# A change to a kernel

A Trainium2 kernel in raw Bass. Each change is traced through the code before it is run; then its result is given, and at the end why.

## The inputs

From the reference program:

~~~python
kernel_name = 'mk_decoder_preln_d1_seqx_r4_682b52'
~~~

The reference program's inputs, by name, type and shape:

~~~text
x: float32 [8, 512, 256]
ctx_1024: float32 [8, 64, 256]
mask_BxSxS2_if1: int32 [8, 512, 64]
L0_attn_w_qkv: float32 [768, 256]
L0_attn_w_out: float32 [256, 256]
L0_xattn_Wq: float32 [256, 256]
L0_xattn_bq: float32 [256]
L0_xattn_Wk: float32 [256, 256]
L0_xattn_bk: float32 [256]
L0_xattn_Wv: float32 [256, 256]
L0_xattn_bv: float32 [256]
L0_xattn_Wo: float32 [256, 256]
L0_xattn_bo: float32 [256]
L0_ffn_Wqkv: float32 [768, 256]
L0_ffn_bqkv: float32 [768]
L0_ffn_Wo: float32 [256, 256]
L0_ffn_bo: float32 [256]
L0_ffn_g1: float32 [256]
L0_ffn_be1: float32 [256]
L0_ffn_g2: float32 [256]
L0_ffn_be2: float32 [256]
L0_ffn_Wg: float32 [8, 256]
L0_ffn_W1: float32 [8, 256, 1024]
L0_ffn_b1: float32 [8, 1024]
L0_ffn_W2: float32 [8, 1024, 256]
L0_ffn_b2: float32 [8, 256]
~~~

## The kernel

This version passes the check below. Parts that the changes do not touch are left out, as marked.

~~~python
from contextlib import ExitStack
from itertools import islice
import concourse.bass as bass
from concourse import mybir
F32 = mybir.dt.float32
BF16 = mybir.dt.bfloat16
I32 = mybir.dt.int32
U32 = mybir.dt.uint32
ALU = mybir.AluOpType
ACT = mybir.ActivationFunctionType
AX = mybir.AxisListType
P = 128
B, S, D = 8, 512, 256
KD = D // P
TILES = S // P
HEADS, HD = 16, 16
WINDOW, PREFIX = 128, 16
CTX = 64
PAIRS = HEADS // 2
# ... lines 20 to 22 left out
STACKS = ((0, 0, 3), (3, 1, 2), (5, 2, 1))
EPS = 1e-5
QK_SCALE = HD ** -0.5
GROUP = 4
GROUPS = HEADS // GROUP
# ... lines 28 to 33 left out
        self.sem = ctx.enter_context(nc.semaphore(name))
        self.per, self.ahead = per, ahead
    def count(self, n, k):
        return n * self.per + (k + self.ahead)
# ... lines 38 to 41 left out
def wait_apart(eng, passed, sem, value):
    eng.wait_ge(sem, value)
    eng.sem_inc(passed.sem, 1)
# ... lines 45 to 55 left out
def layernorm_apply(nc, dve, x, out, moments, rstd, sig_rstd, sig_done, n):
    dve.wait_ge(sig_rstd.sem, sig_rstd.count(n, 1))
    for c in range(TILES):
        nc.vector.tensor_scalar(out[:, c, :], x[:, c, :], moments[:, c, 0:1], rstd[:, c:c + 1],
# ... lines 60 to 75 stand in the diff
HALF_FILLS = len(WINDOW_ORDER) // 2
WINDOW_ORDER[-2:-2] = [(2, 8), (3, 8)]
PROJECTIONS = ("q0", "k0", "q1", "k1")
def attention_program(nc, t, mem, later_loads):
    ctx = ExitStack()
    with ctx:
# ... lines 82 to 99 left out
        w_o2 = sb("w_o2", [P, KD, D])
# ... lines 101 to 129 left out
        shiftT = sb("shiftT", [P, S], BF16)
        shift2, shiftT2 = shift, shiftT
# ... lines 132 to 138 left out
        oT2 = sb("oT2", [P, KD, S])
        xT2 = oT2
        x1 = sb("x1", [P, TILES, D])
# ... lines 142 to 144 left out
        ctxT = sb("ctxT", [P, KD, 2, CTX])
        k2_parts = sb("k2_parts", [P, 3, KD, CTX], BF16)
        k2_rest = sb("k2_rest", [P, KD, CTX])
        k2_rows = sb("k2_rows", [SHIFT_ROWS, HEADS, CTX], BF16)
        v2 = sb("v2", [P, D])
# ... lines 150 to 187 left out
        max_free = signal("max_free", SCORE_MAX, 2 + EARLY_MAX - CROSS_MAX)
# ... lines 189 to 194 left out
        shift2_ready = cross_signal("shift2_ready", 1)
        shiftT2_ready = cross_signal("shiftT2_ready", 1)
        exp_full = signal("exp_full", CROSS_EXP + WINDOW_EXP, -CROSS_EXP)
        exp_done = signal("exp_done", CROSS_EXP + WINDOW_EXP, 2 - CROSS_EXP)
        probs_used = signal("probs_used", CROSS_SUMS + WINDOW_SUMS, 2 - CROSS_SUMS)
        sums_ready = signal("sums_ready", GROUPS)
# ... lines 201 to 204 left out
        oT2_ready = cross_signal("oT2_ready", KD)
        ctxT_ready = signal("ctxT_ready", 1)
        k2_hi = signal("k2_hi", KD)
        k2_left = signal("k2_left", KD)
        k2_mid = signal("k2_mid", 1)
        k2_lo = signal("k2_lo", 1)
        k2_stored = signal("k2_stored", 16 * 3 * KD)
        k2_loaded = signal("k2_loaded", 16 * len(STACKS))
        v2_biased = signal("v2_biased", 1)
        v2_ready = signal("v2_ready", 1)
        mask_ready = cross_signal("mask_ready", 1)
# ... lines 216 to 223 left out
        x1b_ready = cross_signal("x1b_ready", 1)
        x2_ready = cross_signal("x2_ready", 2)
# ... lines 226 to 228 left out
        sp_passed = signal("waits_passed_sync", 0)
# ... lines 230 to 241 left out
        def early_max(n, f):
            lacking = CROSS_MAX if isinstance(n, int) and n == -1 else 0
            return SCORE_MAX - EARLY_MAX + f + lacking
        def window_max(n, f):
# ... lines 246 to 254 stand in the diff
            return order, order.index(name)
        def work_claim(pe, n, name):
# ... lines 257 to 261 left out
            elif order is not FRONT_FILLS:
                pe.wait_ge(*released(n - 1, FILLS[j - 2]))
# ... lines 264 to 276 left out
        with nc.Block() as block:
            @block.sync
            def _(sp):
# ... lines 280 to 314 left out
                def split_front(n, tile):
                    heads = slice(8 * tile, 8 * tile + 8)
                    for part, sig in enumerate((part_hi, part_mid, part_lo)):
                        for side in range(2):
                            sp.wait_ge(sig.sem, sig.next(n, 2 * tile + side + 1))
# ... lines 320 to 326 stand in the diff
                def split_context_queries(n):
                    for tile in range(KD):
                        heads = slice(8 * tile, 8 * tile + 8)
                        for part, sig in enumerate((q2_hi, q2_mid, q2_lo)):
# ... lines 331 to 336 left out
                def stack_shift2(n):
                    sp.wait_ge(shiftT2_ready.sem, shiftT2_ready.count(n, 1))
                    for part in range(2):
                        sp.dma_start(q2_rows[SPLIT_ROWS + part:SPLIT_ROWS + part + 1, :, :],
                                     shiftT2[part * HEADS:(part + 1) * HEADS, :]).then_inc(shift2_stacked.sem, 16)
                def split_context_keys(n):
                    for part, (sig, count) in enumerate(((k2_hi, KD), (k2_mid, 1), (k2_lo, 1))):
                        sp.wait_ge(sig.sem, sig.count(n, count))
                        for tile in range(KD):
                            store_part(t["ctx_k_parts"][part, :, 8 * tile:8 * tile + 8, :], k2_parts[:, part, tile, :], k2_stored)
                    sp.wait_ge(k2_stored.sem, k2_stored.count(n, 16 * 3 * KD))
                    stack_rows(k2_rows[:, :, :], t["ctx_k_parts"], False, k2_loaded)
                def tiles_of(src):
                    return src.rearrange("(c p) d -> p c d", p=P)
                def iteration(n, last):
                    first = isinstance(n, int) and n == 0
                    if not first:
# ... lines 354 to 356 left out
                    if not last:
                        sp.wait_ge(ln_done.sem, ln_done.count(n, TILES))
# ... lines 359 to 365 stand in the diff
                        sp.wait_ge(mask_ready.sem, mask_ready.count(n, 1))
                    sp.dma_start(mask_in[:, :, :], tiles_of(t["mask"][n])).then_inc(mask_loaded.sem, 16)
                    sp.wait_ge(shiftT_ready.sem, shiftT_ready.count(n, 1))
# ... lines 369 to 374 stand in the diff
                    if not first:
                        store_x2(n)
                    if not last:
                        split_front(n, 1)
                def store_x2(n):
                    sp.wait_ge(x2_ready.sem, x2_ready.count(n, 2))
                    sp.dma_start(tiles_of(t["x2"][n - 1]), x1[:, :, :]).then_inc(x2_stored.sem, 16)
                for tile in range(KD):
                    split_front(-1, tile)
# ... lines 384 to 393 left out
                sp.wait_ge(x2_stored.sem, x2_stored.count(B, 16))
            @block.gpsimd
            def _(pool):
# ... lines 397 to 412 left out
                def iteration(n, window=True, cross=True, last=False):
                    if cross:
                        layernorm_rstd(nc, pool, moments2, veps2, eps[:, :], half[:, :], rstd2, ln2_moments, ln2_veps, ln2_rstd, n)
                        pool.wait_ge(ln2_done.sem, ln2_done.count(n, TILES))
                        nc.gpsimd.tensor_tensor(x1[:, :, :], x1[:, :, :],
                                                b_o2[:, :].unsqueeze(1).broadcast_to([P, TILES, D]),
                                                ALU.add).then_inc(x1b_ready.sem, 1)
# ... lines 420 to 425 left out
                    if window:
                        pool.wait_ge(k2_mid.sem, k2_mid.count(n, 1))
# ... lines 428 to 443 left out
            def _(dve):
# ... lines 445 to 448 left out
                def split_rest(n, tiles):
                    for j in tiles:
                        ps = work_take(dve, n, PROJECTIONS[j])
                        dve.wait_ge(part_hi.sem, part_hi.next(n, j + 1))
                        nc.vector.scalar_tensor_tensor(rest[:, j, :], ps, QK_SCALE if j % 2 == 0 else 1.0, parts[:, 0, j, :],
                                                       ALU.mult, ALU.subtract).then_inc(part_rest.sem, 1)
# ... lines 455 to 459 left out
                def maximum(n, place, out_of, f):
                    dve.wait_ge(max_full.sem, max_full.count(n, place + 1))
                    out, src = out_of(f, ps_max[:, place % 2, :])
                    nc.vector.tensor_reduce(out, src, AX.X, ALU.max).then_inc(max_free.sem, 1)
# ... lines 464 to 466 left out
                def window_maxima(n, fills):
                    for f in fills:
                        if f >= EARLY_MAX:
                            maximum(n, window_max(n, f), window_fill, f)
                def context_maxima(n):
                    for f in range(CROSS_MAX):
                        maximum(n, cross_max(n, f), context_fill, f)
                    dve.wait_ge(max_free.sem, max_free.count(n, cross_max(n, CROSS_MAX)))
                    shift_parts(n, top2, shift2, shift2_hi, shift2_ready)
# ... lines 476 to 491 left out
                def normalise_heads(n, g):
                    ps = work_take(dve, n, f"s{g}").rearrange("p (c j w) -> p c j w", c=TILES, w=32)
                    k = g + 1 if g < GROUPS - 1 else 0
                    nc.vector.reciprocal(rsum[:, g % 2, :, :, :], ps[:, :, :, HD:HD + 1]).then_inc(sums_recip.sem, 1)
                    dve.wait_ge(sums_recip.sem, sums_recip.count(n, k))
                    cols = slice(GROUP * HD * g, GROUP * HD * (g + 1))
                    nc.vector.tensor_tensor(heads_out[:, :, cols].rearrange("p c (j w) -> p c j w", w=HD), ps[:, :, :, 0:HD],
# ... lines 499 to 505 stand in the diff
                                            ALU.mult).then_inc(oT2_ready.sem, 1)
                def residual(n, names, base, out, sig):
                    for i, name in enumerate(names):
                        ps = work_take(dve, n, name)
                        nc.vector.tensor_tensor(out[:, 2 * i:2 * i + 2, :], ps.rearrange("p (c d) -> p c d", c=2),
                                                base[:, 2 * i:2 * i + 2, :], ALU.add).then_inc(sig.sem, 1)
# ... lines 512 to 516 left out
                def context_key_rest(n):
                    ps = work_take(dve, n, "k2")
                    dve.wait_ge(k2_hi.sem, k2_hi.count(n, KD))
                    for tile in range(KD):
                        nc.vector.scalar_tensor_tensor(k2_rest[:, tile, :], ps[:, tile * CTX:(tile + 1) * CTX],
                                                       b_k2[:, tile:tile + 1], k2_parts[:, 0, tile, :],
                                                       ALU.add, ALU.subtract).then_inc(k2_left.sem, 1)
                def context_values(n):
                    ps = work_take(dve, n, "v2")
                    nc.vector.tensor_tensor(v2[:, :], ps[:, 0:D], b_v2[:, :], ALU.add).then_inc(v2_biased.sem, 1)
                    dve.wait_ge(v2_biased.sem, v2_biased.count(n, 1))
                    nc.vector.tensor_tensor(v2pair[:, :], v2[:, :], ctx_rows[:, :], ALU.mult).then_inc(v2_ready.sem, 1)
                def iteration(n, window=True, cross=True, last=False):
# ... lines 530 to 541 left out
                    if cross:
                        layernorm_apply(nc, dve, x1, xn2, moments2, rstd2, ln2_rstd, ln2_done, n)
                        dve.wait_ge(mask_loaded.sem, mask_loaded.count(n, 0))
                        nc.vector.tensor_scalar(mask_add[:, :, :, :],
                                                mask_in[:, :, :].unsqueeze(2).broadcast_to([P, TILES, 2, CTX]), 0, NEG_MASK,
                                                ALU.is_equal, ALU.mult).then_inc(mask_ready.sem, 1)
# ... lines 548 to 551 left out
                    if window:
                        window_maxima(n, range(BEFORE_Q0, BEFORE_Q1))
                    if cross:
                        context_query_rest(n, 1)
                    if window:
                        window_maxima(n, range(BEFORE_Q1, BEFORE_V1))
# ... lines 558 to 597 stand in the diff
                        if not last:
                            early_maxima(n, range(EARLY_BEFORE_S2, EARLY_MAX))
                dve.wait_ge(consts_set.sem, 7)
                dve.sem_inc(max_free.sem, 2)
# ... lines 602 to 611 left out
            def _(act):
                def copy_out(n, name, sig, pieces):
                    ps = work_take(act, n, name)
                    for out, src in pieces(ps):
                        nc.scalar.activation(out, src, ACT.Copy).then_inc(sig.sem, 1)
                def features(n, k):
                    copy_out(n, f"xT{k}", xT_ready, lambda ps: [(xT[:, k, :], ps)])
                def high_part(n, j):
                    ps = work_take(act, n, PROJECTIONS[j])
                    nc.scalar.activation(parts[:, 0, j, :], ps, ACT.Copy,
                                         scale=QK_SCALE if j % 2 == 0 else 1.0).then_inc(part_hi.sem, 1)
                def middle_part(n, j):
                    act.wait_ge(part_rest.sem, part_rest.next(n, j + 1))
                    nc.scalar.activation(parts[:, 1, j, :], rest[:, j, :], ACT.Copy).then_inc(part_mid.sem, 1)
                def shift_rows(n, name, out, sig):
                    ps = work_take(act, n, name)
                    nc.scalar.activation(out[:, :], ps.bitcast(BF16)[:, 0:S], ACT.Copy).then_inc(sig.sem, 1)
                def exps(n, user, fills):
                    for f, (lo, width) in fills:
                        act.wait_ge(exp_full.sem, exp_full.count(n, f + 1))
                        nc.scalar.activation(probs[:, user % 2, lo:lo + width], ps_exp[:, f % 2, 0:width],
                                             ACT.Exp).then_inc(exp_done.sem, 1)
                def probs_claim(n, user):
# ... lines 635 to 652 stand in the diff
                            copy_out(n, f"oT{k}", oT_ready, lambda ps: [(oT[:, k, :], ps)])
                    if window:
                        values(n, 0)
                    if cross:
                        for k in range(KD):
                            copy_out(n, f"xT2_{k}", xT2_ready, lambda ps: [(xT2[:, k, :], ps)])
                        for tile in range(KD):
                            ps = work_take(act, n, f"q2_{tile}")
                            nc.scalar.activation(q2_parts[:, 0, tile, :], ps, ACT.Identity,
                                                 bias=b_q2s[:, tile:tile + 1]).then_inc(q2_hi.sem, 1)
                            act.wait_ge(q2_left.sem, q2_left.count(n, tile + 1))
# ... lines 664 to 671 stand in the diff
                        ps = work_take(act, n, "k2")
# ... lines 673 to 707 stand in the diff
                    features(-1, k)
                for tile in range(KD):
                    for side in range(2):
                        high_part(-1, 2 * tile + side)
                    for side in range(2):
# ... lines 713 to 720 left out
            def _(pe):
                def features(n, k):
                    ps = work_claim(pe, n, f"xT{k}")
                    pe.wait_ge(ln_done.sem, ln_done.next(n, TILES))
                    for c in range(TILES):
                        mm = nc.tensor.transpose(ps[:, c * P:(c + 1) * P], xn[:, c, k * P:(k + 1) * P], identf[:, :])
                    mm.then_inc(work_full.sem, 1)
                def queries_or_keys(n, j):
# ... lines 729 to 751 left out
                def max_claim(n, f):
                    pe.wait_ge(max_free.sem, max_free.count(n, f - 1))
                    return ps_max[:, f % 2, :]
                def window_scores(n, f, early=False):
# ... lines 756 to 764 left out
                    q0 = c * P
# ... lines 766 to 781 left out
                def shift_transposes(n, name, src, ready):
                    ps = work_claim(pe, n, name)
                    pe.wait_ge(ready.sem, ready.count(n, 1))
                    for c in range(TILES):
                        mm = nc.tensor.transpose(ps.bitcast(BF16)[:, c * P:(c + 1) * P], src[:, c, :], ident[:, :])
                    mm.then_inc(work_full.sem, 1)
                def exp_claim(n, f):
# ... lines 789 to 795 stand in the diff
                            ps = exp_claim(n, f)
                            nc.tensor.matmul(ps[:, 0:mask.shape[-1]], ident[:, :], mask, start=True, stop=False, skip_group_check=True)
                            for i, kt in enumerate(tiles):
                                q0, q1 = kt * P, min(kt + 2, TILES) * P
                                mm = nc.tensor.matmul(ps[:, 256 * i:256 * i + q1 - q0], k_rows[:, h, kt * P:(kt + 1) * P],
                                                      q_rows[:, h, q0:q1], start=False, stop=True, skip_group_check=True)
                            mm.then_inc(exp_full.sem, 1)
# ... lines 803 to 807 left out
                    for j, h in enumerate(group_heads(g)):
                        mm = nc.tensor.matmul(ps[32 * j:32 * j + 32, 0:256], k_rows[:, h, 0:32], q_rows[:, h, 256:512],
                                              start=False, stop=True, skip_group_check=True)
# ... lines 811 to 821 stand in the diff
                    pr = probs[:, g % 2, :]
                    for j, h in enumerate(group_heads(g)):
                        if kt < TILES:
                            q0, q1 = kt * P, min(kt + 2, TILES) * P
                            lhsT = v_ones[:, kt, h, :]
                            rhs = pr[:, HEAD_COLS * j + 256 * kt:HEAD_COLS * j + 256 * kt + q1 - q0]
                        else:
                            q0, q1 = 256, 512
# ... lines 830 to 833 left out
                    if kt == TILES:
                        mm.then_inc(probs_used.sem, 1)
                def sums_transposes(n, g):
                    ps = work_claim(pe, n, f"s{g}")
                    pe.wait_ge(sums_ready.sem, sums_ready.count(n, g + 1 if g < GROUPS - 1 else 0))
                    for c in range(TILES):
                        mm = nc.tensor.transpose(ps[:, c * P:(c + 1) * P], sums[:, g % 2, c * P:(c + 1) * P], identf[:, :])
                    mm.then_inc(work_full.sem, 1)
# ... lines 842 to 848 left out
                def output(n, names, src, w, ready):
# ... lines 850 to 858 left out
                def source_features(n):
                    ps = work_claim(pe, n, "ctxT")
                    pe.wait_ge(ctx_loaded.sem, ctx_loaded.count(n, 32))
# ... lines 862 to 868 stand in the diff
                        for k in range(KD):
                            mm = nc.tensor.matmul(ps[:, tile * CTX:(tile + 1) * CTX], w_k2[:, k, tile * P:(tile + 1) * P],
# ... lines 871 to 876 stand in the diff
                                              start=(k == 0), stop=(k == KD - 1))
# ... lines 878 to 885 left out
                def context_queries(n, tile):
                    pe.wait_ge(xT2_ready.sem, xT2_ready.count(n, KD))
                    ps = work_claim(pe, n, f"q2_{tile}")
                    for k in range(KD):
# ... lines 890 to 900 stand in the diff
                        nc.tensor.matmul(ps.rearrange("p (h k) -> p h k", h=8), ident[:, :],
# ... lines 902 to 907 left out
                        mm.then_inc(max_full.sem, 1)
# ... lines 909 to 915 stand in the diff
                    for odd in range(2):
                        mm = nc.tensor.matmul(ps[CTX * odd:CTX * odd + CTX, :], k2_rows[:, 2 * i + odd, :], q2_rows[:, 2 * i + odd, :],
                                              start=False, stop=True, skip_group_check=True)
                    mm.then_inc(exp_full.sem, 1)
                def context_values(n, tile, side):
                    if side == 0:
# ... lines 922 to 931 stand in the diff
                                              v2pair[:, w] if side == 0 else ctx_rows[:, 0:32],
                                              probs[:, tile, 512 * j:512 * j + 512],
                                              start=True, stop=True, skip_group_check=True)
                    if side == 1:
                        mm.then_inc(probs_used.sem, 1)
                def iteration(n, window=True, cross=True, last=False):
                    def maxima(lo, hi):
                        if window:
                            for f in range(max(lo, EARLY_MAX), hi):
                                window_scores(n, f)
# ... lines 942 to 958 left out
                    maxima(BEFORE_Q0, BEFORE_Q1)
                    if cross:
                        context_queries(n, 1)
                    maxima(BEFORE_Q1, BEFORE_V1)
# ... lines 963 to 1021 stand in the diff
                                sums_transposes(n, 2)
                            for f in islice(early, 2 if j else 0):
                                window_scores(n, f, early=True)
                pe.wait_ge(first_loaded.sem, 16 * (1 + KD))
                pe.sem_inc(probs_used.sem, 2)
# ... lines 1027 to 1076 left out
        elif name in ("b_v", "b_o", "g1", "be1"):
# ... lines 1078 to 1083 left out
def mixing_program(nc, t, mem, consts, keep):
    ctx = ExitStack()
    with ctx:
# ... lines 1087 to 1116 left out
        shiftT = sb("m_shiftT", [P, S], BF16)
# ... lines 1118 to 1126 left out
        first = sb("m_first", [P, TILES])
# ... lines 1128 to 1170 left out
        max_free = signal("m_max_free", TILES, 2)
# ... lines 1172 to 1174 left out
        exp_full = signal("m_exp_full", TILES)
        exp_done = signal("m_exp_done", TILES, 2)
        probs_used = signal("m_probs_used", TILES, 2)
# ... lines 1178 to 1200 left out
        sp_passed = signal("m_waits_passed_sync", 0)
# ... lines 1202 to 1227 left out
        with nc.Block() as block:
# ... lines 1229 to 1321 left out
            def _(dve):
                def ln_statistics(m):
                    dve.wait_ge(x_loaded.sem, x_loaded.count(m, 16 * B))
# ... lines 1325 to 1335 left out
                def maxima(n):
                    for c in range(TILES):
                        dve.wait_ge(max_full.sem, max_full.count(n, c + 1))
                        nc.vector.tensor_reduce(top[:, c, :], ps_max[:, c % 2, :].rearrange("p (h k) -> p h k", h=MH),
                                                AX.X, ALU.max).then_inc(max_free.sem, 1)
# ... lines 1341 to 1506 left out
                def features(n):
                    for k in range(KD):
                        ps = work_claim(pe, n, f"xT{k}")
                        pe.wait_ge(ln_done.sem, ln_done.count(n, TILES))
                        for c in range(TILES):
                            mm = nc.tensor.transpose(ps[:, c * P:(c + 1) * P], xn[:, c, k * P:(k + 1) * P], identf[:, :])
                        mm.then_inc(work_full.sem, 1)
                def queries_or_keys(n, tiles):
                    pe.wait_ge(xT_ready.sem, xT_ready.count(n, KD))
                    for j in tiles:
                        ps = work_claim(pe, n, ("q0", "q1", "k0", "k1")[j])
                        for k in range(KD):
                            mm = nc.tensor.matmul(ps, w_qkv[:, k, j * P:(j + 1) * P], xT[:, k, :],
                                                  start=(k == 0), stop=(k == KD - 1))
                        mm.then_inc(work_full.sem, 1)
# ... lines 1522 to 1544 left out
                def shift_transposes(n):
                    ps = work_claim(pe, n, "shiftT")
                    pe.wait_ge(shift_ready.sem, shift_ready.count(n, 1))
                    for c in range(TILES):
                        mm = nc.tensor.transpose(ps.bitcast(BF16)[:, c * P:(c + 1) * P], shift[:, c, :], ident[:, :])
                    mm.then_inc(work_full.sem, 1)
# ... lines 1551 to 1813 left out
                def features(j, s):
                    act.wait_ge(yT_full.sem, yT_full.count(j, 1))
                    nc.scalar.activation(yT[:, s, :], ps_yT[:, s, 0:KD * P], ACT.Copy).then_inc(yT_ready.sem, 1)
# ... lines 1817 to 1826 left out
                def features(i, u):
                    await_row(pe, i, u)
                    for k in range(KD):
                        mm = nc.tensor.transpose(ps_yT[:, u % 2, k * P:(k + 1) * P], row[:, u % UNROLL, k * P:(k + 1) * P],
                                                 identf[:, :])
                    mm.then_inc(yT_full.sem, 1)
# ... lines 1833 to 1884 left out
    first = np.where(i[None, :] < PREFIX, 0, previous)
# ... lines 1886 to 1944 left out
~~~

## The check

Each version is built for the chip and then run in the instruction-level simulator with its race detector on. The run must end, and the outputs must be finite and agree with the reference within bounds. A version can fail by a data race, a semaphore race, a deadlock, NaN or inf, wrong values, a read of memory that it has not written, or a refusal by the build. The simulator fills memory that was never written with NaN and refuses most reads of bytes that still belong to an earlier tile.

## Change 1, to the kernel above

~~~diff
--- before.py
+++ after.py
@@ -60,16 +60,15 @@
                                 ALU.subtract, ALU.mult).then_inc(sig_done.sem, 1)
 CROSS_FILLS = ["s3", "oT0", "oT1", "out0", "out1", "xT2_0", "xT2_1", "q2_0", "q2_1", "shiftT2", "out2_0", "out2_1"]
 FRONT_FILLS = ["xT0", "xT1", "q0", "k0", "q1", "k1"]
-FILLS = ["s3", "oT0", "oT1", "out0", "out1", "v0", "xT2_0", "xT2_1", "q2_0", "q2_1", "v1", "vg", "shiftT2", "ctxT",
-         "k2", "v2", "shiftT", "xT0", "xT1", "q0", "k0", "out2_0", "out2_1", "q1", "s0", "k1", "s1", "s2"]
+FILLS = ["s3", "oT0", "oT1", "out0", "out1", "v0", "xT2_0", "xT2_1", "q2_0", "q2_1", "v1", "vg", "ctxT", "k2", "shiftT",
+         "shiftT2", "xT0", "xT1", "q0", "k0", "s0", "q1", "s1", "k1", "out2_0", "out2_1", "v2", "s2"]
 FIRST_FILLS = [f for f in FILLS if f not in CROSS_FILLS]
 LAST_FILLS = [f for f in FILLS if f not in FRONT_FILLS]
 CROSS_MAX, WINDOW_MAX = 2 * TILES, 30
 EARLY_MAX = 4
-EARLY_BEFORE_S2 = min(EARLY_MAX, GROUP + 1)
+EARLY_BEFORE_S2 = min(EARLY_MAX, 1)
 SCORE_MAX = CROSS_MAX + WINDOW_MAX
-BEFORE_HEADS, BEFORE_OUTPUT, BEFORE_V0, BEFORE_XT2, BEFORE_Q0, BEFORE_Q1, BEFORE_V1 = 2, 4, 6, 8, 10, 12, 16
-BEFORE_CROSS, BEFORE_SHIFT2 = 24, 26
+BEFORE_HEADS, BEFORE_OUTPUT, BEFORE_V0, BEFORE_XT2, BEFORE_Q0, BEFORE_Q1, BEFORE_V1 = 4, 6, 8, 10, 12, 14, 20
 CROSS_EXP, WINDOW_EXP = PAIRS, 9 * GROUPS
 CROSS_SUMS, WINDOW_SUMS = KD, GROUPS
 WINDOW_ORDER = [(c, j) for half in range(2) for c in range(TILES) for j in range(8) if j // (2 if c == 0 else 4) == half]
@@ -246,9 +245,19 @@
             late = f - EARLY_MAX
             if isinstance(n, int) and n == 0:
                 return CROSS_MAX + late
-            return late if f < BEFORE_CROSS else late + CROSS_MAX
+            return late
         def cross_max(n, f):
-            return (0 if isinstance(n, int) and n == B else BEFORE_CROSS) - EARLY_MAX + f
+            return (0 if isinstance(n, int) and n == B else WINDOW_MAX) - EARLY_MAX + f
+        def exp_window(n, g):
+            first = isinstance(n, int) and n == 0
+            return 9 * g + (CROSS_EXP if first or g >= GROUPS // 2 else 0)
+        def exp_cross(n, i):
+            return i + (0 if isinstance(n, int) and n == B else 9 * GROUPS // 2)
+        def user_window(n, g):
+            first = isinstance(n, int) and n == 0
+            return g + (CROSS_SUMS if first or g >= GROUPS // 2 else 0)
+        def user_cross(n, tile):
+            return tile + (0 if isinstance(n, int) and n == B else GROUPS // 2)
         def work_place(n, name):
             special = {-1: FRONT_FILLS, 0: FIRST_FILLS, B - 1: LAST_FILLS, B: CROSS_FILLS}
             order = special.get(n, FILLS) if isinstance(n, int) else FILLS
@@ -320,7 +329,7 @@
                             store_part(t["qk_parts"][side, part, :, heads, :], parts[:, part, 2 * tile + side, :],
                                        qk_stored[tile])
                     if not (isinstance(n, int) and n == -1):
-                        wait_apart(sp, sp_passed, exp_full.sem, exp_full.count(n, CROSS_EXP + WINDOW_EXP // KD * (tile + 1)))
+                        wait_apart(sp, sp_passed, exp_full.sem, exp_full.count(n, exp_window(n, GROUPS // KD * (tile + 1) - 1) + 9))
                     sp.wait_ge(qk_stored[tile].sem, qk_stored[tile].next(n, 16 * 6))
                     stack_rows(q_rows[:, heads, :], t["qk_parts"][0, :, :, heads, :], True, rows_loaded[tile])
                     stack_rows(k_rows[:, heads, :], t["qk_parts"][1, :, :, heads, :], False, rows_loaded[tile])
@@ -359,7 +368,6 @@
                         load_x(n + 1)
                     if not first:
                         split_context_queries(n)
-                        stack_shift2(n)
                         sp.wait_ge(x1_ready.sem, x1_ready.count(n, 2))
                     sp.dma_start(x_res[:, :, :], tiles_of(t["x"][n])).then_inc(xres_loaded.sem, 16)
                     if not first:
@@ -369,6 +377,8 @@
                     for part in range(2):
                         sp.dma_start(q_rows[SPLIT_ROWS + part:SPLIT_ROWS + part + 1, :, :],
                                      shiftT[part * HEADS:(part + 1) * HEADS, :]).then_inc(shift_stacked.sem, 16)
+                    if not first:
+                        stack_shift2(n)
                     if not last:
                         split_front(n, 0)
                     split_context_keys(n)
@@ -499,7 +509,7 @@
                                             rsum[:, g % 2, :, :, :].broadcast_to([P, TILES, GROUP, HD]),
                                             ALU.mult).then_inc(heads_ready.sem, 1)
                 def normalise_cross(n, tile):
-                    dve.wait_ge(probs_used.sem, probs_used.count(n, tile + 1))
+                    dve.wait_ge(probs_used.sem, probs_used.count(n, user_cross(n, tile) + 1))
                     nc.vector.reciprocal(rden[:, :], ps_out[:, 1, :]).then_inc(out2_recip.sem, 1)
                     dve.wait_ge(out2_recip.sem, out2_recip.count(n, tile + 1))
                     nc.vector.tensor_tensor(oT2[:, tile, :], ps_out[:, 0, :], rden[:, :],
@@ -558,40 +568,35 @@
                         if isinstance(n, int) and n == 0:
                             dve.wait_ge(consts_loaded.sem, 16 * N_CONST)
                         prefix_values(n)
-                        window_maxima(n, range(BEFORE_V1, BEFORE_CROSS))
-                    if cross:
-                        context_maxima(n)
-                    if window:
-                        window_maxima(n, range(BEFORE_CROSS, WINDOW_MAX))
-                        dve.wait_ge(max_free.sem, max_free.count(n, SCORE_MAX - EARLY_MAX))
+                        window_maxima(n, range(BEFORE_V1, WINDOW_MAX))
+                        dve.wait_ge(max_free.sem, max_free.count(n, window_max(n, WINDOW_MAX)))
                         nc.vector.tensor_tensor(top[:, 2:4, :], top[:, 2:4, :], top_prefix[:, :, :],
                                                 ALU.max).then_inc(top_joined.sem, 1)
                         dve.wait_ge(top_joined.sem, top_joined.count(n, 1))
                         shift_parts(n, top, shift, shift_hi, shift_ready)
+                    if cross:
+                        context_maxima(n)
+                    if window:
                         context_key_rest(n)
                         if not last:
                             ln_first(n + 1)
+                            split_rest(n, (0, 1))
+                        normalise_heads(n, 0)
                     if cross:
                         normalise_cross(n, 0)
-                    if cross:
-                        dve.wait_ge(probs_used.sem, probs_used.count(n, KD))
-                    if window:
-                        context_values(n)
-                    if cross:
-                        normalise_cross(n, 1)
-                        dve.wait_ge(x1b_ready.sem, x1b_ready.count(n, 1))
-                    if window:
-                        if not last:
-                            split_rest(n, (0, 1))
-                    if cross:
-                        residual(n, ("out2_0", "out2_1"), x1, x1, x2_ready)
                     if window:
                         if not last:
                             split_rest(n, (2,))
-                        normalise_heads(n, 0)
-                        if not last:
-                            split_rest(n, (3,))
                         normalise_heads(n, 1)
+                    if cross:
+                        normalise_cross(n, 1)
+                    if window and not last:
+                        split_rest(n, (3,))
+                    if cross:
+                        dve.wait_ge(x1b_ready.sem, x1b_ready.count(n, 1))
+                        residual(n, ("out2_0", "out2_1"), x1, x1, x2_ready)
+                    if window:
+                        context_values(n)
                         if not last:
                             early_maxima(n, range(EARLY_BEFORE_S2))
                         normalise_heads(n, 2)
@@ -635,18 +640,19 @@
                     act.wait_ge(probs_used.sem, probs_used.count(n, user - 1))
                 def head_exps(n, g, j):
                     cols = [(HEAD_COLS * j, 512), (HEAD_COLS * j + 512, 384)] if j < GROUP else [(GROUP * HEAD_COLS, 256)]
-                    exps(n, CROSS_SUMS + g, list(enumerate(cols, CROSS_EXP + 9 * g + 2 * j)))
+                    exps(n, user_window(n, g), list(enumerate(cols, exp_window(n, g) + 2 * j)))
                 def group_sums(n, g):
-                    act.wait_ge(probs_used.sem, probs_used.count(n, CROSS_SUMS + g + 1))
+                    act.wait_ge(probs_used.sem, probs_used.count(n, user_window(n, g) + 1))
                     if not (isinstance(n, int) and n == 0 and g < 2):
                         act.wait_ge(heads_ready.sem, heads_ready.count(n, g - 1))
                     nc.scalar.activation(sums[:, g % 2, :], ps_out[:, g % 2, :], ACT.Copy).then_inc(sums_ready.sem, 1)
                 def values(n, i):
                     copy_out(n, f"v{i}", v_ready, lambda ps: [
                         (v_ones[:, 2 * i:2 * i + 2, :, 0:HD], ps.rearrange("p (c h w) -> p c h w", c=2, w=HD))])
-                def cross_exps(n, tile):
-                    probs_claim(n, tile)
-                    exps(n, tile, [(4 * tile + j, (512 * j, 512)) for j in range(4)])
+                def cross_exp(n, i):
+                    if i % 4 == 0:
+                        probs_claim(n, user_cross(n, i // 4))
+                    exps(n, user_cross(n, i // 4), [(exp_cross(n, i), (512 * (i % 4), 512))])
                 def iteration(n, window=True, cross=True, last=False):
                     if cross:
                         for k in range(KD):
@@ -664,8 +670,6 @@
                             nc.scalar.activation(q2_parts[:, 1, tile, :], q2_rest[:, tile, :], ACT.Copy).then_inc(q2_mid.sem, 1)
                     if window:
                         values(n, 1)
-                    if cross:
-                        shift_rows(n, "shiftT2", shiftT2, shiftT2_ready)
                     if window:
                         copy_out(n, "ctxT", ctxT_ready, lambda ps: [
                             (ctxT[:, :, :, :].rearrange("p k r c -> p (k r c)"), ps[:, 0:KD * P])])
@@ -673,35 +677,52 @@
                         for tile in range(KD):
                             nc.scalar.activation(k2_parts[:, 0, tile, :], ps[:, tile * CTX:(tile + 1) * CTX], ACT.Identity,
                                                  bias=b_k2[:, tile:tile + 1]).then_inc(k2_hi.sem, 1)
-                    if cross:
-                        cross_exps(n, 0)
-                    if window:
                         shift_rows(n, "shiftT", shiftT, shiftT_ready)
-                    if cross:
-                        cross_exps(n, 1)
-                    if window:
-                        for g in range(GROUPS):
-                            probs_claim(n, CROSS_SUMS + g)
+                    front = window and not last
+                    if window:
+                        probs_claim(n, user_window(n, 0))
+                    for j in range(GROUP + 1):
+                        if window:
+                            head_exps(n, 0, j)
+                        if j == 0 and cross:
+                            shift_rows(n, "shiftT2", shiftT2, shiftT2_ready)
+                        if j in (2, 3) and front:
+                            features(n, j - 2)
+                    if window:
+                        act.wait_ge(k2_left.sem, k2_left.count(n, KD))
+                        nc.scalar.activation(k2_parts[:, 1, :, :], k2_rest[:, :, :], ACT.Copy).then_inc(k2_mid.sem, 1)
+                        probs_claim(n, user_window(n, 1))
+                        for j in range(GROUP + 1):
+                            head_exps(n, 1, j)
+                            if j in (1, 3) and front:
+                                high_part(n, j // 2)
+                            if j in (2, 4) and front:
+                                middle_part(n, j // 2 - 1)
+                        group_sums(n, 0)
+                    if cross:
+                        for i in range(4):
+                            cross_exp(n, i)
+                    if window:
+                        group_sums(n, 1)
+                    for i in range(4, PAIRS):
+                        if cross:
+                            cross_exp(n, i)
+                        if i == 5 and front:
+                            high_part(n, 2)
+                    if front:
+                        middle_part(n, 2)
+                    if window:
+                        for g in (2, 3):
+                            probs_claim(n, user_window(n, g))
                             for j in range(GROUP + 1):
                                 head_exps(n, g, j)
-                                if last:
-                                    continue
-                                if g == 0 and j in (1, 2):
-                                    features(n, j - 1)
-                                if g == 1 and j in (1, 3):
-                                    middle_part(n, j // 2)
-                                if g == 1 and j in (0, 2):
-                                    high_part(n, j // 2)
-                                if g == 2 and j in (2, 4):
-                                    middle_part(n, 1 + j // 2)
-                                if g == 2 and j in (1, 3):
-                                    high_part(n, 2 + j // 2)
-                            if g == 0:
-                                act.wait_ge(k2_left.sem, k2_left.count(n, KD))
-                                nc.scalar.activation(k2_parts[:, 1, :, :], k2_rest[:, :, :], ACT.Copy).then_inc(k2_mid.sem, 1)
-                            else:
-                                group_sums(n, g - 1)
-                        group_sums(n, GROUPS - 1)
+                                if (g, j) == (2, 1) and front:
+                                    high_part(n, 3)
+                                if (g, j) == (3, 0) and front:
+                                    middle_part(n, 3)
+                            if g == 3:
+                                group_sums(n, 2)
+                        group_sums(n, 3)
                 act.wait_ge(consts_set.sem, 7)
                 act.sem_inc(exp_done.sem, 2)
                 for k in range(KD):
@@ -789,7 +810,7 @@
                     pe.wait_ge(exp_done.sem, exp_done.count(n, f - 1))
                     return ps_exp[:, f % 2, :]
                 def window_shifted(n, g, j):
-                    f = CROSS_EXP + 9 * g + 2 * j
+                    f = exp_window(n, g) + 2 * j
                     if j < GROUP:
                         h = group_heads(g)[j]
                         for tiles, mask in (((0, 1), mask_kq[:, 0:512]), ((2, 3), mask_kq[:, 256:640])):
@@ -811,11 +832,14 @@
                     mm.then_inc(exp_full.sem, 1)
                 def window_values(n, g, kt):
                     if kt == 0:
-                        if g >= 2:
-                            pe.wait_ge(sums_ready.sem, sums_ready.count(n, g - 1))
-                        elif not (isinstance(n, int) and n == 0):
+                        if isinstance(n, int) and n == 0:
+                            if g >= 2:
+                                pe.wait_ge(sums_ready.sem, sums_ready.count(n, g - 1))
+                        elif g >= 2:
                             pe.wait_ge(oT2_ready.sem, oT2_ready.count(n, KD))
-                        pe.wait_ge(exp_done.sem, exp_done.count(n, CROSS_EXP + 9 * g + 9))
+                        else:
+                            pe.wait_ge(sums_ready.sem, sums_ready.count(n, 0))
+                        pe.wait_ge(exp_done.sem, exp_done.count(n, exp_window(n, g) + 9))
                         if g == 0:
                             pe.wait_ge(v_ready.sem, v_ready.count(n, 2))
                             pe.wait_ge(vprefix_ready.sem, vprefix_ready.count(n, 1))
@@ -862,7 +886,7 @@
                     for k in range(KD):
                         mm = nc.tensor.transpose(ps[:, k * P:(k + 1) * P], ctx_in[:, k * P:(k + 1) * P], identf[:, :])
                     mm.then_inc(work_full.sem, 1)
-                def source_kv(n):
+                def source_keys(n):
                     ps = work_claim(pe, n, "k2")
                     pe.wait_ge(ctxT_ready.sem, ctxT_ready.count(n, 1))
                     for tile in range(KD):
@@ -871,6 +895,7 @@
                                                   ctxT[:, k, 0, :], start=(tile == 0 and k == 0), stop=(k == KD - 1),
                                                   skip_group_check=True)
                     mm.then_inc(work_full.sem, 1)
+                def source_values(n):
                     ps = work_claim(pe, n, "v2")
                     for k in range(KD):
                         mm = nc.tensor.matmul(ps[:, 0:D], ctxT[:, k, :, :].rearrange("p r c -> p (r c)"), w_v2[:, k, :],
@@ -890,11 +915,12 @@
                         mm = nc.tensor.matmul(ps, w_q2[:, k, tile * P:(tile + 1) * P], xT2[:, k, :],
                                               start=(k == 0), stop=(k == KD - 1))
                     mm.then_inc(work_full.sem, 1)
-                def context_scores(n):
-                    pe.wait_ge(mask_ready.sem, mask_ready.count(n, 1))
-                    pe.wait_ge(k2_loaded.sem, k2_loaded.count(n, 0))
-                    for f in range(CROSS_MAX):
-                        tile, c = f // TILES, f % TILES
+                def context_scores(n, tile):
+                    if tile == 0:
+                        pe.wait_ge(mask_ready.sem, mask_ready.count(n, 1))
+                        pe.wait_ge(k2_loaded.sem, k2_loaded.count(n, 0))
+                    for c in range(TILES):
+                        f = TILES * tile + c
                         if c == 0:
                             pe.wait_ge(q2_loaded[tile].sem, q2_loaded[tile].count(n, 16 * len(STACKS)))
                         ps = max_claim(n, cross_max(n, f))
@@ -909,7 +935,7 @@
                 def context_shifted(n, i):
                     if i == 0:
                         pe.wait_ge(shift2_stacked.sem, shift2_stacked.count(n, 32))
-                    ps = exp_claim(n, i)
+                    ps = exp_claim(n, exp_cross(n, i))
                     for c in range(TILES):
                         nc.tensor.matmul(ps[:, c * P:(c + 1) * P], mask_add[:, c, :, :].rearrange("p r k -> p (r k)"),
                                          ident[:, :], start=(c == 0), stop=False, skip_group_check=True)
@@ -922,10 +948,11 @@
                         if tile == 0:
                             pe.wait_ge(v2_ready.sem, v2_ready.count(n, 0))
                         if tile == 0:
-                            pe.wait_ge(sums_ready.sem, sums_ready.count(n, 0))
+                            left = 0 if isinstance(n, int) and n == B else GROUPS // 2
+                            pe.wait_ge(sums_ready.sem, sums_ready.count(n, left))
                         else:
                             pe.wait_ge(oT2_ready.sem, oT2_ready.count(n, 1))
-                        pe.wait_ge(exp_done.sem, exp_done.count(n, 4 * tile + 4))
+                        pe.wait_ge(exp_done.sem, exp_done.count(n, exp_cross(n, 4 * tile + 3) + 1))
                     for j in range(GROUP):
                         w = slice(32 * (4 * tile + j), 32 * (4 * tile + j) + 32)
                         mm = nc.tensor.matmul(ps_out[32 * j:32 * j + 32, side, :],
@@ -963,59 +990,69 @@
                     if window:
                         values(n, 1)
                         prefix_values(n)
-                    maxima(BEFORE_V1, BEFORE_CROSS)
-                    if cross:
-                        context_scores(n)
-                    maxima(BEFORE_CROSS, BEFORE_SHIFT2)
-                    if cross:
-                        shift_transposes(n, "shiftT2", shift2, shift2_ready)
+                    maxima(BEFORE_V1, WINDOW_MAX)
                     if window:
                         source_features(n)
-                    maxima(BEFORE_SHIFT2, WINDOW_MAX)
-                    if window:
-                        source_kv(n)
-                    if cross:
-                        for i in range(PAIRS // 2):
-                            context_shifted(n, i)
-                        for side in range(2):
-                            context_values(n, 0, side)
-                    if window:
+                    if cross:
+                        context_scores(n, 0)
+                    if window:
+                        source_keys(n)
                         shift_transposes(n, "shiftT", shift, shift_ready)
                     if cross:
-                        for i in range(PAIRS // 2, PAIRS):
-                            context_shifted(n, i)
-                    if cross:
-                        for side in range(2):
-                            context_values(n, 1, side)
+                        context_scores(n, 1)
+                    front = window and not last
                     if window:
                         pe.wait_ge(shift_stacked.sem, shift_stacked.count(n, 32))
-                        for j in range(GROUP + 1):
+                    for j in range(GROUP + 1):
+                        if window:
                             window_shifted(n, 0, j)
-                            if j in (1, 2) and not last:
-                                features(n, j - 1)
+                        if j == 0 and cross:
+                            shift_transposes(n, "shiftT2", shift2, shift2_ready)
+                        if j in (2, 3) and front:
+                            features(n, j - 2)
+                    if window:
                         for j in range(GROUP + 1):
                             window_shifted(n, 1, j)
                             window_values(n, 0, j)
-                            if j in (0, 2) and not last:
+                            if j in (1, 3) and front:
                                 queries_or_keys(n, j // 2)
-                    if cross:
-                        output(n, ("out2_0", "out2_1"), oT2, w_o2, oT2_ready)
-                    if window:
-                        for j in range(GROUP + 1):
-                            window_shifted(n, 2, j)
+                    for j in range(GROUP + 1):
+                        if j < PAIRS // 2 and cross:
+                            context_shifted(n, j)
+                        if window:
                             window_values(n, 1, j)
                             if j == 2:
                                 sums_transposes(n, 0)
-                            elif j in (1, 3) and not last:
-                                queries_or_keys(n, 2 + j // 2)
-                        early = iter(range(0 if last else EARLY_MAX))
+                    if cross:
+                        for side in range(2):
+                            context_values(n, 0, side)
+                    for i in range(PAIRS // 2, PAIRS):
+                        if cross:
+                            context_shifted(n, i)
+                        if i == 5 and front:
+                            queries_or_keys(n, 2)
+                        if i == 6 and window:
+                            sums_transposes(n, 1)
+                    if cross:
+                        for side in range(2):
+                            context_values(n, 1, side)
+                    if window:
                         for j in range(GROUP + 1):
+                            window_shifted(n, 2, j)
+                            if j == 1 and front:
+                                queries_or_keys(n, 3)
+                    early = iter(range(EARLY_MAX if front else 0))
+                    for j in range(GROUP + 1):
+                        if window:
                             window_shifted(n, 3, j)
                             window_values(n, 2, j)
-                            if j == 0:
-                                sums_transposes(n, 1)
-                            for f in islice(early, 1):
-                                window_scores(n, f, early=True)
+                        if j == 2 and cross:
+                            output(n, ("out2_0", "out2_1"), oT2, w_o2, oT2_ready)
+                        if j == 3 and window:
+                            source_values(n)
+                        for f in islice(early, j > 3):
+                            window_scores(n, f, early=True)
+                    if window:
                         for j in range(GROUP + 1):
                             window_values(n, 3, j)
                             if j == 1:
~~~

### Trace

1. Hunks in order.
   - FILLS is reordered: shiftT before shiftT2, and s0, q1, s1, k1, out2, v2 interleaved. EARLY_BEFORE_S2 becomes 1 and the BEFORE_* thresholds shift.
   - Context maxima now come after all window maxima, at WINDOW_MAX. The new index functions exp_window, exp_cross, user_window and user_cross put the cross exps after window groups 0 and 1.
   - SP: the exp_full wait in split_front is renumbered, and stack_shift2 moves behind the shiftT stacking.
   - DVE: normalise_cross, residual, split_rest and context_values are reordered.
   - ACT: cross exps go between groups 1 and 2, and shiftT2 goes after the first head exps.
   - PE: the same reorder, source_kv is split in two, and the ps_out guards (sums_ready, oT2_ready) change.

2. Does the PE claim order match FILLS? A middle trip claims ctxT, k2, shiftT, shiftT2 (after window_shifted 0,0), xT0, xT1, q0, k0 (group 1, j=1,3), s0 (j==2), q1 (i==5), s1 (i==6), k1 (group 2, j==1), out2_0, out2_1, v2, s2. FILLS lists the same sequence, with PROJECTIONS index 2 = q1 and 3 = k1. The order agrees.

3. Can the two-slot work ring lock up? The visible wait uses `FILLS[j - 2]`.
   - q1 needs k0 released: DVE runs `split_rest(n, (0, 1))` before normalise_heads 0.
   - s1 needs s0, which normalise_heads(0) takes. k1 needs q1, taken by split_rest 2 before normalise_heads 1; its part_hi comes from ACT at i==5, and PE has issued q1 by then.
   - out2_0 needs s1 (normalise_heads 1), out2_1 needs k1 (split_rest 3), v2 needs out2_0 (residual), and s2 needs out2_1.
   Every consumer precedes the wait that depends on it, so no cycle shows.

4. Exp numbering. For n=0, exp_window = 9g+8, and the signal's ahead of -8 makes that start at 0. For a middle n: groups 0,1 take places 0..17, cross takes 18..25, groups 2,3 take 26..43. That is 44 in all, equal to CROSS_EXP + WINDOW_EXP. For n=B cross is 0..7. The issue order on PE (group 0, group 1, context_shifted 0..7, group 2, group 3) matches, as does ACT's exps order. Probs users are 0,1, then cross 2,3, then 4,5, and the parities agree with `probs[:, g % 2, :]` and `probs[:, tile, ...]`. These close.

5. ps_out slots. Cross tile 0 writes both sides once `sums_ready.count(n, left)` with left=2 is reached, so both window sums are copied out. Tile 1 waits oT2_ready 1, and group 2 waits oT2_ready KD. Group 0 of the next trip waits sums_ready.count(n, 0), all four sums of the previous trip; DVE's reads of ps_out ended before that through oT2_ready, on which group 2 waited. Ordered.

6. Maxima and early scores. Places: window 0..25, context 26..33, early 34..37; SCORE_MAX is 38. `islice(early, j > 3)` gives one score at j=4, then three follow after s2. DVE takes one before normalise_heads(2) and three after. Consistent.

7. Buffers whose protection came from the old order: which cross reads now run later? context_shifted reads `k2_rows[:, 2 * i + odd, :]`, `q2_rows` and mask_add; context_values reads v2pair. v2pair is rewritten by DVE's context_values, which follows normalise_cross(1), whose `user_cross(n, tile) + 1` wait covers both tiles' matmuls. mask_add and q2_rows are rewritten in the next trip, behind ACT or DVE work that follows the cross exps. Those hold.

8. `k2_rows` is different: its next contents are loaded by SP within the same trip. The signal `k2_loaded` has no ahead, and context_scores waits `k2_loaded.count(n, 0)`, the loads of trips up to n-1. So cross trip n uses the rows loaded in n-1, while SP's `split_context_keys(n)` issues `stack_rows(k2_rows[:, :, :], t["ctx_k_parts"], False, k2_loaded)` for trip n+1 into the one buffer. What holds that DMA until PE's context_shifted(n, 7) has read?

9. SP's waits before that load, for n=1:
   - shiftT_ready of trip 1, then stack_shift2 waits shiftT2_ready, both set before or during group 0's exps.
   - split_front(1, 0) waits part_hi, part_mid and part_lo up to 2, then `exp_full.count(n, exp_window(n, 1) + 9)`, that is place 18. Places 0..17 are window groups 0 and 1. Cross places 18..25 are not included. Formerly the value was 8+18=26 with cross at 0..7, so all cross fills were covered.
   - split_context_keys waits k2_hi, k2_mid, k2_lo, then k2_stored.

10. Does k2_mid cover it? In the old ACT order both cross_exps calls precede group 0 and the k2_mid activation. In the new order `k2_parts[:, 1, :, :]` with `.then_inc(k2_mid.sem, 1)` comes after group 0 and before group 1, ahead of every cross_exp. k2_left comes from DVE's context_key_rest, before normalise_cross. k2_lo is made by the pool after `pool.wait_ge(k2_mid.sem, ...)`; its remaining lines are left out, as are the body of stack_rows and the producer of part_lo. The printed part inputs do not help either: middle_part(1) sits at j==4 of group 1, and rest 0,1 come from split_rest before normalise_cross. No printed wait mentions a cross exp_full, exp_done or probs_used.

11. Reader side: PE's context_shifted(1, 0..7) waits for shift2_stacked, exp_claim and earlier PE work, never for k2_loaded of trip 1. In the other direction, the DMA can be issued once place 18 has passed and the k2 stores have landed, while PE is still on fills 18..25. The Trainium skill's DMA page says the ordering available to an author is the completion semaphore; here neither side waits on the other. SBUF k2_rows is therefore written by a DMA queue and read by PE with nothing between. Trips 1..B-1 all have this; trip 0 has no cross, and trip B has no window work.

12. Could other waits on SP's path block it by accident? store_x2(n), which depends on x2_ready and so on the cross outputs, stands after split_context_keys. The rows_loaded transfers in between wait for nothing on cross. Nothing accidental closes the gap.

13. Remaining spots. q_rows and k_rows tile 0 are heads 0..7, covered by place 18; tile 1 by exp_window(3)+9=44. stack_shift2 writes the shift rows of q2_rows after the previous trip's cross exps, since ACT is FIFO. No new operand kind or engine appears.

14. Weighing: slots, numbering and ps_out guards hold together, and no deadlock was found. The lost ordering on k2_rows follows from printed lines and is met first in trip 1. The race detector should report a DMA write of k2_rows against context_shifted's matmul read. Wrong values would be secondary. The main doubt is a hidden wait in the pool or in stack_rows.

Verdict before the run: it fails with a data race (chance of passing: 10 in 100).

### Result

The version failed with a data race.

~~~text
RaceCondition: Single-core race (core 0)
WRITE(k2_rows) without proper synchronization with prior op READ(k2_rows) which is PE instruction #745, but this WRITE is only synchronized with PE instructions through #736. The current op is SDMA packets on HWDGE queue of SP (qSPDynamicHW) engines 0,1,2,3,4,5,6,7,8,9,10,11,12,13,14,15 (#143 on engine 0).
Prior Instruction I-3006 :  PE Matmult out=[dt.float32@ps_b_set:[[1024, 64], [1, 512]]] in=[dt.bfloat16@q2_rows_set:[[8192, 98], [1, 512]], dt.bfloat16@k2_rows_set:[[1024, 98], [1, 64]]] start_tensor_calc=False stop_tensor_calc=True tile_size=(128, 64) tile_position=(0, 0) 
Current Instruction I-309 :  SP DMACopy wait:S[k2_stored]>=R[SP_tmp_306] out=[dt.bfloat16@k2_rows_set:[[1024, 48], [1, 1024]]] in=[dt.bfloat16@ctx_k_parts_set:[[1024, 48], [1, 1024]]] queue=qSPDynamicHW mode=Copy oob_is_err=True cce_op=AluOpType.bypass single_packet=False ant_dge_precooked=True  update:S[k2_loaded]+=16
~~~

## Trying a fix

Steps 8 to 11 found this fault: current I-309 is the `stack_rows` DMA writing `k2_rows`; prior I-3006, PE #745, is a `context_shifted` read, but synchronization reaches only PE #736. The load must wait for cross place 25, since `k2_mid` now comes earlier.

~~~diff
--- before.py
+++ after.py
@@ -354,4 +354,5 @@
                         for tile in range(KD):
                             store_part(t["ctx_k_parts"][part, :, 8 * tile:8 * tile + 8, :], k2_parts[:, part, tile, :], k2_stored)
+                    wait_apart(sp, sp_passed, exp_full.sem, exp_full.count(n, exp_cross(n, PAIRS - 1) + 1))
                     sp.wait_ge(k2_stored.sem, k2_stored.count(n, 16 * 3 * KD))
                     stack_rows(k2_rows[:, :, :], t["ctx_k_parts"], False, k2_loaded)
~~~

The wait asks for 26 places of `exp_full`, so all eight cross fills have read `k2_rows` before its reload. In trip 0 the count is 18, already reached by window groups 0 and 1. PE needs none of the held loads to reach place 25, so no cycle shows. PE alone increments `exp_full`, in order, so no semaphore race is expected. The remaining risk is a second lost ordering in left-out lines. Chance of passing: 80 in 100.

The patched version passed the check.

The pass confirms that the added wait orders the reload behind the cross reads; the patched version was not run on a chip. It cures the fault and gives up the reload's overlap with the cross fills. SP is in order, but `store_x2(n)`, next behind the reload, already waits for `x2_ready`, which from trip 1 on comes after the cross fills, and `split_front(n, 1)` stands behind it, so neither has to wait for a later fill than before. A `probs_used` wait covering those fills would also serve. That PE needs no held load rested partly on left-out lines.

## Why change 1 failed

A DMA that refills a buffer whose last reader is another engine, here PE, needs a wait, its own or an earlier one of the issuing engine, direct or through other signals, that covers the buffer's last read; its wait on `k2_stored` concerns only the stores to DRAM. The rule comes from the message and the code. Before the change at least two things protected these rows: the `exp_full` value in `split_front(n, 0)`, 8 + 18 = 26, lay past cross places 0..7, and ACT's `k2_mid` increment followed both `cross_exps`.

On a chip. A chip would be exposed as well: the Trainium skill's architecture overview calls unsynchronised concurrent access to the same memory a real hazard. Keys overwritten mid-read would give wrong scores (not run).

The trace in hindsight. The forecast of a data race was right. Steps 8 to 11 decided it: the place-18 wait, the early `k2_mid` and the missing cross wait lead to exactly the pair in the message.

Steps 10 and 14 left open a hidden wait in the pool lines or in `stack_rows`; the message settles that none protected that read. It does not name the trip, so trip 1 in step 14 remains likely. Step 3's absence of a deadlock rests partly on left-out lines. The failing run did not settle it, but the patched version ran to its end with the same work order and one wait more, which bears it out.

To carry over. When a reorder moves the readers of a single buffer later in the trip, recompute every wait value and every early signal standing before the DMA that refills it, and check that one of them still covers the last read.
